# A change to a kernel

A Trainium2 kernel in raw Bass. Each change is traced through the code before it is run; then its result is given, and at the end why.

## The inputs

From the reference program:

~~~python
kernel_name = 'mk_gnn_resnorm_d4_gnn_r8_ff4a90'
~~~

The reference program's inputs, by name, type and shape:

~~~text
x: float32 [6250, 64]
src: int32 [206250]
dst: int32 [206250]
edge_attr_32: float32 [206250, 32]
edge_attr_64: float32 [206250, 64]
L0_gnn_Wq: float32 [64, 64]
L0_gnn_Wk: float32 [64, 64]
L0_gnn_Wv: float32 [64, 64]
L0_gnn_Wo: float32 [64, 64]
L1_gnn_W1n: float32 [64, 128]
L1_gnn_b1n: float32 [128]
L1_gnn_W2n: float32 [128, 64]
L1_gnn_b2n: float32 [64]
L1_gnn_W1e: float32 [32, 64]
L1_gnn_b1e: float32 [64]
L1_gnn_W2e: float32 [64, 64]
L1_gnn_b2e: float32 [64]
L1_gnn_res_w: float32 [1]
L1_gnn_dp_scale: float32 [1]
L1_gnn_gamma: float32 [64]
L1_gnn_beta: float32 [64]
L2_gnn_Wq: float32 [64, 64]
L2_gnn_Wk: float32 [64, 64]
L2_gnn_We: float32 [64, 64]
L2_gnn_Wv: float32 [64, 64]
L3_gnn_W1: float32 [64, 128]
L3_gnn_b1: float32 [128]
L3_gnn_W2: float32 [128, 64]
L3_gnn_b2: float32 [64]
~~~

## The kernel

This version passes the check below. Parts that the changes do not touch are left out, as marked.

~~~python
import concourse.bass as bass
from concourse import mybir
from contextlib import ExitStack
from types import SimpleNamespace
P = 128
GROUP = 8
CHUNK = 4
BIG = 1.0e30
SLOPE = 0.1
EPS = 1.0e-5
CHAIN2 = 4
def build_gnn(nc, x, src, dst, edge_attr_32, edge_attr_64,
              L0_gnn_Wq, L0_gnn_Wk, L0_gnn_Wv, L0_gnn_Wo,
              L1_gnn_W1n, L1_gnn_b1n, L1_gnn_W2n, L1_gnn_b2n, L1_gnn_W1e, L1_gnn_b1e,
              L1_gnn_W2e, L1_gnn_b2e, L1_gnn_res_w, L1_gnn_dp_scale, L1_gnn_gamma, L1_gnn_beta,
              L2_gnn_Wq, L2_gnn_Wk, L2_gnn_We, L2_gnn_Wv,
              L3_gnn_W1, L3_gnn_b1, L3_gnn_W2, L3_gnn_b2, out):
    f32, i32 = mybir.dt.float32, mybir.dt.int32
    ALU, ACT, AX = mybir.AluOpType, mybir.ActivationFunctionType, mybir.AxisListType.X
    N, D = x.shape
    E = src.shape[0]
    H = 4
    DH = D // H
    DE = edge_attr_32.shape[1]
    HID = L3_gnn_W1.shape[1]
    A = D + H
    TILES = -(-E // P)
    GROUPS = -(-TILES // GROUP)
    GROUPS += GROUPS % 2
    PAIRS = GROUPS // 2
    EG = GROUP * P
    LAST = GROUPS - 1
    TAIL_TILES = (E - LAST * EG) // P
    TAIL_ROWS = (E - LAST * EG) % P
    assert 0 < TAIL_TILES < GROUP and TAIL_ROWS
    CG = 7
    CHAINS = -(-GROUPS // CG)
    SG = CHAINS * CG
    LEN = CG * EG
    SP_ = H * CHAINS
    assert SP_ <= P
    NAT = -(-SG * GROUP // P)
    FULL = TILES - 1
    NODE_TILES = -(-(N + P) // P)
    NODE_TILES += -NODE_TILES % CHUNK
    CHUNKS = NODE_TILES // CHUNK
    NPAD = NODE_TILES * P
    NREM = N % P
    NFULL = N // P
    CD = CHUNK * D
    CP = CHUNK * P
    def dram(name, shape, dt=f32):
        return nc.dram_tensor(name, shape, dt, kind="Internal").ap()
# ... lines 54 to 66 left out
    with ctx:
        def sb(name, shape, dt=f32):
            return ctx.enter_context(nc.sbuf_tensor(name, shape, dt))
        def sem(name):
            return ctx.enter_context(nc.semaphore(name))
        def sems(prefix, names):
            return SimpleNamespace(**{n: sem(f"{prefix}_{n}") for n in names.split()})
        src_idx = sb("src_idx", [P, NAT * P], i32)
# ... lines 75 to 78 left out
        ident = sb("ident", [P, P])
# ... lines 80 to 84 left out
        w_2n = sb("w_2n", [HID, D])
        w_1e = sb("w_1e", [P, P // DE, 2 * D])
        w_2e = sb("w_2e", [P, D])
        w_nat = sb("w_nat", [D, 4 * D])
        w_2 = sb("w_2", [D, 3 * D])
        w_e = sb("w_e", [P, 2 * D])
        w_g1 = sb("w_g1", [D, HID])
        w_g2 = sb("w_g2", [HID, D])
        b_1n = sb("b_1n", [HID, 1])
        b_1e = sb("b_1e", [P, 1])
        b_g1 = sb("b_g1", [HID, 1])
        b_2n = sb("b_2n", [1, D])
        b_2e = sb("b_2e", [1, D])
        b_g2 = sb("b_g2", [P, D])
        gamma = sb("gamma", [P, D])
        beta = sb("beta", [P, D])
        gains = sb("gains", [P, 2])
        gain = sb("gain", [P, 1])
        index = sb("index", [P, 2, GROUP], i32)
        rows = sb("rows", [P, 2, GROUP, 2 * D])
        window = sb("window", [P, 2, GROUP, D])
        onehot = sb("onehot", [P, 2, GROUP, P])
        onehot_t = sb("onehot_t", [P, 2, GROUP, P])
        message = sb("message", [P, 2, GROUP, A])
        product = sb("product", [P, 2, GROUP, D])
        score = sb("score", [P, 2, H * GROUP])
        score_t = sb("score_t", [H * GROUP, 2, P])
        edge_in = sb("edge_in", [P, 2, GROUP, D])
        edge_t = sb("edge_t", [P, 2, 4, P])
        hidden_t = onehot_t
        big = sb("big", [P, 3 * (LEN + 2)])
        line_s = big[0:SP_, 0:LEN]
        line_d = big[0:SP_, LEN:2 * LEN + 2]
        line_r = big[0:SP_, 2 * LEN + 2:3 * LEN + 4]
        chain_cols = sb("chain_cols", [P, 8])
        chain_rows = sb("chain_rows", [1, 4, P])
        bank = [ctx.enter_context(nc.psum_tensor(f"bank{i}", [P, 2, 512], f32)) for i in range(4)]
        def banks(n, k=1):
            return bank[n // 2][:, n % 2, :] if k == 1 else bank[n // 2][:].rearrange("p a b -> p (a b)")
        block = ctx.enter_context(nc.Block())
        def gathers(name):
            return [sem(f"{name}_gathered{u}") for u in range(2)]
        filled = sem("filled")
        consts = sem("consts")
# ... lines 129 to 159 left out
        A0 = sems("scores", "index onehot onehot_ps onehot_t expanded product score score_ps score_t")
        A0.gathered, A0.window = gathers("scores"), [sem(f"scores_window{u}") for u in range(2)]
        A0.spilled, A0.stored = [sem(f"scores_v_out{u}") for u in range(2)], [sem(f"scores_out{u}") for u in range(2)]
# ... lines 163 to 165 left out
        B0.gathered, B0.edge = gathers("gated"), [sem(f"gated_edge{u}") for u in range(2)]
        C0 = sems("attend", "index onehot onehot_ps onehot_t expanded edge_ps edge_t edge_mm chain weights "
                            "message reduced added")
        C0.gathered, C0.window = gathers("attend"), [sem(f"attend_window{u}") for u in range(2)]
        C0.edge = [sem(f"attend_edge{u}") for u in range(2)]
        G0 = sems("gin_a", "index onehot reduced added")
        G0.gathered = gathers("gin_a")
        G1 = sems("gin_b", "index onehot reduced added")
        G1.gathered = gathers("gin_b")
        NATW = NAT * P
# ... lines 176 to 184 left out
        W = NODE_TILES * D
# ... lines 186 to 193 left out
        chunk_m = big[:, at + 3 * CP + 3 * CD:at + 3 * CP + 4 * CD].rearrange("p (t f) -> p t f", f=D)
# ... lines 195 to 197 left out
        stage_a = big[:, at + CD:at + CD + CP]
        assert at + CD + CP <= 3 * (LEN + 2)
        chunk_x = banks(0)[0:D, :]
        chunk_a = banks(1)[:, 0:CHUNK * A].rearrange("p (t f) -> p t f", f=A)
        chunk_u = banks(4)[:, :]
        chunk_v = banks(5)[:, 0:CD].rearrange("p (t f) -> p t f", f=D)
        def chunk_w(t):
            return bank[1][:, t // 2, (t % 2) * 3 * D:(t % 2 + 1) * 3 * D]
        def tiles(i):
            return bass.ds(i * CHUNK, CHUNK)
        def loop_pairs(eng, body):
            body(0, True, False)
            with eng.Fori(1, PAIRS - 1) as i:
                body(i, False, False)
            body(PAIRS - 1, False, True)
        def loop_chunks(eng, body):
            body(0, True)
            with eng.Fori(1, CHUNKS) as i:
                body(i, False)
        def heads(ap):
            return ap.rearrange("p t (h d) -> p t h d", h=H)
        def blocks_of(v):
            c = FULL // P
            yield (slice(0, P), slice(0, c), slice(0, P)), v[0:c * P * P].rearrange("(c p e) -> p c e", p=P, e=P)
            yield (slice(0, FULL - c * P), c, slice(0, P)), v[c * P * P:FULL * P].rearrange("(p e) -> p e", e=P)
            yield (slice(FULL - c * P, FULL - c * P + 1), c, slice(0, E - FULL * P)), v[FULL * P:E].rearrange("(p e) -> p e", p=1)
        def row_of(v):
            return v.rearrange("(a n) -> a n", a=1)
# ... lines 226 to 242 left out
        WEIGHTS_IN = 16 * len(weight_loads)
        GRAPH_IN = 16 * 6
        assert NFULL % CHUNK == 0
        NODES_IN = 16 * (NFULL // CHUNK + 1)
        LINES_OUT = 16 * (3 + SG - GROUPS)
        def store_tables(sp, K, parts):
            with sp.Fori(0, CHUNKS) as i:
                sp.wait_ge(K.proj, parts * (i + 1))
                if parts == 2:
                    sp.dma_start(kv_table.rearrange("(t p) f -> p t f", p=P)[:, tiles(i), :],
                                 chunk_p[:, :, 0:2 * D]).then_inc(K.table, 16)
                    sp.dma_start(q_table.rearrange("(t p) f -> p t f", p=P)[:, tiles(i), :],
                                 chunk_p[:, :, 2 * D:3 * D]).then_inc(K.table, 16)
                else:
                    sp.dma_start(xt_table.rearrange("(t p) f -> p t f", p=P)[:, tiles(i), :],
                                 chunk_p[:, :, 0:D]).then_inc(K.table, 16)
        def load_edges(sp, C, edges, g, u, first, tail):
            to = edge_in[:, u, :, :].rearrange("p k f -> p (k f)")[:, 0:GROUP * edges.shape[1]].rearrange(
                "p (k f) -> p k f", k=GROUP)
            if not first:
                sp.wait_ge(C.edge_ps, g - 1)
            if not tail:
                sp.dma_start(to, edges[bass.ds(g * EG, EG), :].rearrange("(k p) f -> p k f", p=P)).then_inc(C.edge[u], 16)
            else:
                at = LAST * EG
                sp.dma_start(to[:, 0:TAIL_TILES, :], edges[at:at + TAIL_TILES * P, :].rearrange(
                    "(k p) f -> p k f", p=P)).then_inc(C.edge[u], 16)
                sp.dma_start(to[0:TAIL_ROWS, TAIL_TILES, :], edges[at + TAIL_TILES * P:E, :]).then_inc(C.edge[u], 16)
        def edge_landed(i, tail):
            return 16 * (PAIRS - 1) + 32 if tail else 16 * (i + 1)
        def load_windows(sp, C, regs, edges):
            if C is A0:
                sp.wait_ge(K0.table, 32 * CHUNKS)
            else:
                sp.wait_ge(K2.table, 32 * CHUNKS)
            def body(i, first, last):
                for u in range(2):
                    g = 2 * i + u
                    if edges is not None:
                        load_edges(sp, C, edges, g, u, first, last and u == 1)
                    if not first:
                        sp.wait_ge(C.expanded, g - 1)
                        sp.nop()
                    sp.load(regs, starts[0:1, bass.ds(g * GROUP, GROUP)])
                    for k in range(GROUP):
                        at = sp.snap(regs[k], min_val=0, max_val=N - 1)
                        sp.dma_start(window[:, u, k, :], q_table[bass.ds(at, P), :]).then_inc(C.window[u], 16)
            loop_pairs(sp, body)
        def line_views(h):
            on = slice(h * CHAINS, (h + 1) * CHAINS)
            return (line_s[on, :].rearrange("c (g n) -> c g n", g=CG),
                    s_edges.rearrange("(c g) (h k) e -> h c g (k e)", g=CG, h=H)[h],
                    line_d[on, :],
                    line_r[on, 0:LEN].rearrange("c (g n) -> c g n", g=CG),
                    p_edges.rearrange("(c g) (h k) e -> h c g (k e)", g=CG, h=H)[h])
# ... lines 298 to 311 left out
        def values_dma(sp):
            for u in range(2):
                sp.wait_ge(A0.spilled[u], 16 * PAIRS)
            sp.wait_ge(probs_out, 16 * H)
            def body(i, first, last):
                for u in range(2):
                    g = 2 * i + u
                    if not first:
                        sp.wait_ge(A1.message, g - 1)
                    sp.dma_start(edge_in[:, u, :, :].rearrange("p k f -> p (k f)"),
                                 v_edges[bass.ds(g, 1)].rearrange("a p n -> (a p) n")).then_inc(A1.edge[u], 16)
                    sp.dma_start(score_t[:, u, :], p_edges[bass.ds(g, 1)].rearrange("a r e -> (a r) e")).then_inc(A1.probs[u], 16)
            loop_pairs(sp, body)
        def gated_dma(sp):
            loop_pairs(sp, lambda i, first, last: [
                load_edges(sp, B0, edge_attr_32, 2 * i + u, u, first, last and u == 1) for u in range(2)])
        def gathered_rows(u, width):
            return rows[:, u, :, :].rearrange("p k f -> p (k f)")[:, 0:GROUP * width].rearrange("p (k f) -> p k f", k=GROUP)
        def gather(pool, C, table, width, users):
            def body(i, first, last):
                for u in range(2):
                    g = 2 * i + u
                    if not first:
                        for s, n in users:
                            if isinstance(s, list):
                                pool.wait_ge(s[u], n * i)
                            else:
                                pool.wait_ge(s, n * (g - 1))
                    nc.gpsimd.tensor_copy(index[:, u, :], src_idx[:, bass.ds(g * GROUP, GROUP)]).then_inc(C.index, 1)
                    pool.wait_ge(C.index, g + 1)
                    pool.wait_ge(consts, 4)
                    for k in range(GROUP):
                        pool.indirect_dma_start(gathered_rows(u, width)[:, k, :], None, table,
                                                bass.IndirectOffsetOnAxis(index[:, u, k:k + 1], 0)
                                                ).then_inc(C.gathered[u], 16)
            loop_pairs(pool, body)
        def landed(i):
            return 16 * GROUP * (i + 1)
        def stage_nodes(act, K, i, first):
            if not first:
                act.wait_ge(K.xt_ps, i)
            nc.scalar.copy(stage_x, nodes[:, tiles(i), :]).then_inc(K.staged, 1)
        def stage_sums(act, O, i, first, width):
            if not first:
                act.wait_ge(O.acc_ps, i)
            nc.scalar.copy(stage_a[0:width, :], acc[0:width, bass.ds(i * CP, CP)]).then_inc(O.staged, 1)
        def stage_act(act, O, C, width):
            act.wait_ge(C.added, GROUP * GROUPS)
            loop_chunks(act, lambda i, first: stage_sums(act, O, i, first, width))
        def square_root(act, n):
            act.wait_ge(variance, n)
            nc.scalar.activation(stats[:, 1, :], stats[:, 1, :], ACT.Sqrt).then_inc(root, 1)
        def copy_projections(act, K, parts):
            def body(i, first):
                stage_nodes(act, K, i, first)
                act.wait_ge(K.xt_ps, i + 1)
                nc.scalar.copy(chunk_t, chunk_x).then_inc(K.xt, 1)
                act.wait_ge(K.proj_ps, i + 1)
                if not first:
                    act.wait_ge(K.table, 16 * parts * i)
                nc.scalar.copy(chunk_p[:, 0:2, :], bank[1][:, 0, 0:6 * D].rearrange("p (t f) -> p t f", t=2)).then_inc(K.proj, 1)
                nc.scalar.copy(chunk_p[:, 2:4, :], bank[1][:, 1, 0:6 * D].rearrange("p (t f) -> p t f", t=2)).then_inc(K.proj, 1)
            loop_chunks(act, body)
        def scores_act(act):
            def body(i, first, last):
                for u in range(2):
                    g = 2 * i + u
                    act.wait_ge(A0.onehot_ps, g + 1)
                    if not first:
                        act.wait_ge(A0.expanded, g - 1)
                    nc.scalar.copy(onehot_t[:, u, :, :], bank[u][:].rearrange("p a (k j) -> p (a k) j", j=P)
                                   ).then_inc(A0.onehot_t, 1)
                    act.wait_ge(A0.gathered[u], landed(i))
                    act.dma_start(v_edges[bass.ds(g, 1)].rearrange("a p (k f) -> (a p) k f", k=GROUP),
                                  rows[:, u, :, D:2 * D]).then_inc(A0.spilled[u], 16)
                    act.wait_ge(A0.score_ps, g + 1)
                    if not first:
                        act.wait_ge(A0.stored[u], 16 * i)
                    nc.scalar.mul(score_t[:, u, :], bank[3][0:H * GROUP, u, 0:P], DH ** -0.5).then_inc(A0.score_t, 1)
                    act.wait_ge(A0.score_t, g + 1)
                    act.dma_start(s_edges[bass.ds(g, 1)].rearrange("a r e -> (a r) e"), score_t[:, u, :]
                                  ).then_inc(A0.stored[u], 16)
            loop_pairs(act, body)
        def mixed_act(act):
            act.wait_ge(A1.added, GROUP * GROUPS)
            def body(i, first):
                stage_sums(act, O0, i, first, A)
                act.wait_ge(O0.mixed_ps, i + 1)
                if not first:
                    act.wait_ge(O0.proj_ps, i)
                nc.scalar.copy(chunk_t, chunk_x).then_inc(O0.mixed_t, 1)
            loop_chunks(act, body)
        def mlp_act(act):
            act.wait_ge(normed, 1)
            def body(i, first):
                stage_nodes(act, K1, i, first)
                act.wait_ge(K1.xt_ps, i + 1)
                nc.scalar.copy(chunk_t, chunk_x).then_inc(K1.xt, 1)
                act.wait_ge(K1.hid_ps, i + 1)
                if not first:
                    act.wait_ge(K1.leaky, i)
                nc.scalar.activation(chunk_h, chunk_u, ACT.Identity, bias=b_1n[:, 0:1]).then_inc(K1.hid, 1)
                act.wait_ge(K1.proj_ps, i + 1)
                if not first:
                    act.wait_ge(K1.table, 16 * i)
                nc.scalar.copy(chunk_p[:, :, 0:D], chunk_v).then_inc(K1.proj, 1)
            loop_chunks(act, body)
        def gated_act(act):
            def body(i, first, last):
                for u in range(2):
                    g = 2 * i + u
                    act.wait_ge(B0.edge_ps, g + 1)
                    if not first:
                        act.wait_ge(B0.hid_ps, g - 1)
                    nc.scalar.copy(edge_t[:, u, 0:2, :], bank[2][:, 0, 0:2 * P].rearrange("p (m e) -> p m e", m=2)
                                   ).then_inc(B0.edge_t, 1)
                    act.wait_ge(B0.hid_ps, g + 1)
                    if not first:
                        act.wait_ge(B0.edge_mm, g - 1)
                    hid = bank[1][:].rearrange("p a (k e) -> p (a k) e", e=P)
                    nc.scalar.activation(hidden_t[0:D, u, :, :], hid[0:D], ACT.Identity, bias=b_1e[0:D, 0:1]
                                         ).then_inc(B0.hid, 1)
                    nc.scalar.activation(hidden_t[D:P, u, :, :], hid[D:P], ACT.Relu, bias=b_1e[D:P, 0:1]
                                         ).then_inc(B0.hid, 1)
            loop_pairs(act, body)
        def attend_act(act):
            def body(i, first, last):
                for u in range(2):
                    g = 2 * i + u
                    act.wait_ge(C0.onehot_ps, g + 1)
                    if not first:
                        act.wait_ge(C0.expanded, g - 1)
                        act.wait_ge(C0.edge_mm, g - 1)
                    nc.scalar.copy(onehot_t[:, u, :, :], bank[1][:].rearrange("p a (k j) -> p (a k) j", j=P)
                                   ).then_inc(C0.onehot_t, 1)
                    act.wait_ge(C0.edge_ps, g + 1)
                    nc.scalar.copy(edge_t[:, u, :, :], bank[3][:, 0, :].rearrange("p (m e) -> p m e", m=4)
                                   ).then_inc(C0.edge_t, 1)
                    act.wait_ge(C0.chain, CHAIN2 * (g + 1))
                    if not first:
                        act.wait_ge(C0.reduced, g - 1)
                    nc.scalar.activation(message[:, u, :, D:A], score[:, u, :].rearrange("p (k h) -> p k h", h=H),
                                         ACT.Exp, scale=DH ** -0.5).then_inc(C0.weights, 1)
            loop_pairs(act, body)
        def gin_act(act):
            act.wait_ge(G0.added, GROUP * GROUPS)
            def body(i, first):
                stage_nodes(act, M3, i, first)
                act.wait_ge(M3.hid_ps, i + 1)
                nc.scalar.activation(chunk_h, chunk_u, ACT.Relu, bias=b_g1[:, 0:1]).then_inc(M3.hid, 1)
                act.wait_ge(M3.proj_ps, i + 1)
                nc.scalar.copy(mix[:, tiles(i), :], chunk_v).then_inc(M3.proj, 1)
            loop_chunks(act, body)
        def turn_nodes(pe, i, K):
            pe.wait_ge(K.staged, i + 1)
            pe.wait_ge(consts, 4)
            for t in range(CHUNK):
                last = nc.tensor.transpose(chunk_x[:, t * P:(t + 1) * P],
                                           stage_x[:, t, :], ident[:])
            last.then_inc(K.xt_ps, 1)
        def project(pe, K, w):
            def body(i, first):
                if not first:
                    pe.wait_ge(K.xt, i)
                turn_nodes(pe, i, K)
                pe.wait_ge(K.xt, i + 1)
                if not first:
                    pe.wait_ge(K.proj, 2 * i)
                for t in range(CHUNK):
                    last = nc.tensor.matmul(chunk_w(t), chunk_t[:, t * P:(t + 1) * P], w[:], start=True, stop=True)
                last.then_inc(K.proj_ps, 1)
            loop_chunks(pe, body)
        def expand(C, u, to):
            for k in range(GROUP):
                last = nc.tensor.matmul(to[:, k * D:(k + 1) * D], onehot_t[:, u, k, :], window[:, u, k, :],
                                        start=True, stop=True)
            last.then_inc(C.expanded, 1)
        def turn_onehots(C, u, to):
            for k in range(GROUP):
                last = nc.tensor.transpose(to[:, k // 4, k % 4 * P:(k % 4 + 1) * P], onehot[:, u, k, :], ident[:])
            last.then_inc(C.onehot_ps, 1)
        def reduce(C, u, to, width, of):
            for k in range(GROUP):
                last = nc.tensor.matmul(to[0:width, k // 4, k % 4 * P:(k % 4 + 1) * P], of(k), onehot[:, u, k, :],
                                        start=True, stop=True)
            last.then_inc(C.reduced, 1)
        def scores_pe(pe):
            pe.wait_ge(K0.proj, 2 * CHUNKS)
            def body(i, first, last):
                for u in range(2):
                    g = 2 * i + u
                    pe.wait_ge(A0.onehot, g + 1)
                    if not first:
                        pe.wait_ge(A0.onehot_t, g - 1)
                    pe.wait_ge(consts, 4)
                    turn_onehots(A0, u, bank[u])
                    pe.wait_ge(A0.onehot_t, g + 1)
                    pe.wait_ge(A0.window[u], landed(i))
                    if not first:
                        pe.wait_ge(A0.product, g - 1)
                    expand(A0, u, bank[2][:, u, :])
                    pe.wait_ge(A0.score, g + 1)
                    if not first:
                        pe.wait_ge(A0.score_t, g - 1)
                    pe.wait_ge(consts, 4)
                    nc.tensor.transpose(bank[3][0:H * GROUP, u, 0:P], score[:, u, :], ident[:]).then_inc(A0.score_ps, 1)
            loop_pairs(pe, body)
        def chains_pe(pe):
            for n in range(2):
                pe.wait_ge(chains_dve, 2 * n + 1)
                for m in range(2):
                    last = nc.tensor.transpose(banks(0)[0:1, m * P:m * P + SP_], chain_cols[0:SP_, 4 * n + m:4 * n + m + 1],
                                               ident[0:SP_, 0:SP_])
                last.then_inc(chains_ps, 1)
                pe.wait_ge(chains_dve, 2 * n + 2)
                nc.tensor.transpose(banks(1)[0:SP_, 0:1], chain_rows[0:1, 2, n:n + SP_],
                                    ident[0:1, 0:1]).then_inc(chains_ps, 1)
        def values_pe(pe):
            def body(i, first, last):
                for u in range(2):
                    g = 2 * i + u
                    pe.wait_ge(A1.probs[u], 16 * (i + 1))
                    if not first:
                        pe.wait_ge(A1.message, g - 1)
                    pe.wait_ge(consts, 4)
                    nc.tensor.transpose(bank[3][:, u, 0:H * GROUP], score_t[:, u, :], ident[0:H * GROUP, 0:H * GROUP]
                                        ).then_inc(A1.weights_ps, 1)
                    pe.wait_ge(A1.message, g + 1)
                    if not first:
                        pe.wait_ge(A1.added, GROUP * (g - 1))
                    reduce(A1, u, bank[u], A, lambda k: message[:, u, k, :])
            loop_pairs(pe, body)
        def turn_sums(pe, O, C, width):
            def body(i, first):
                if not first:
                    pe.wait_ge(O.mixed if O is O2 else O.added, i)
                turn_chunk_sums(pe, i, O, width)
            loop_chunks(pe, body)
        def turn_chunk_sums(pe, i, O, width):
            pe.wait_ge(O.staged, i + 1)
            pe.wait_ge(consts, 4)
            for t in range(CHUNK):
                last = nc.tensor.transpose(chunk_a[:, t, 0:width], stage_a[0:width, t * P:(t + 1) * P],
                                           ident[0:width, 0:width])
            last.then_inc(O.acc_ps, 1)
        def mix_out_pe(pe):
            def body(i, first):
                if not first:
                    pe.wait_ge(O0.mixed, i)
                turn_chunk_sums(pe, i, O0, A)
                pe.wait_ge(O0.mixed, i + 1)
                if not first:
                    pe.wait_ge(O0.mixed_t, i)
                pe.wait_ge(consts, 4)
                for t in range(CHUNK):
                    last = nc.tensor.transpose(chunk_x[:, t * P:(t + 1) * P], chunk_m[:, t, :], ident[:])
                last.then_inc(O0.mixed_ps, 1)
                pe.wait_ge(O0.mixed_t, i + 1)
                if not first:
                    pe.wait_ge(O0.added, i)
                for t in range(CHUNK):
                    last = nc.tensor.matmul(chunk_v[:, t, :], chunk_t[:, t * P:(t + 1) * P], w_o[:], start=True, stop=True)
                last.then_inc(O0.proj_ps, 1)
            loop_chunks(pe, body)
        def mlp_pe(pe):
            pe.wait_ge(normed, 1)
            def body(i, first):
                if not first:
                    pe.wait_ge(K1.xt, i)
                turn_nodes(pe, i, K1)
                pe.wait_ge(K1.xt, i + 1)
                if not first:
                    pe.wait_ge(K1.hid, i)
                nc.tensor.matmul(chunk_u, w_1n[:], chunk_t, start=True, stop=True).then_inc(K1.hid_ps, 1)
                pe.wait_ge(K1.leaky, i + 1)
                if not first:
                    pe.wait_ge(K1.proj, i)
                for t in range(CHUNK):
                    nc.tensor.matmul(chunk_v[:, t, :], chunk_l[:, t * P:(t + 1) * P], w_2n[:], start=True, stop=False)
                    last = nc.tensor.matmul(chunk_v[:, t, :], ones[:], b_2n[:], start=False, stop=True)
                last.then_inc(K1.proj_ps, 1)
            loop_chunks(pe, body)
        def gated_pe(pe):
            pe.wait_ge(w_scaled, 2)
            pe.wait_ge(K1.proj, CHUNKS)
            def body(i, first, last_pair):
                for u in range(2):
                    g = 2 * i + u
                    pe.wait_ge(B0.edge[u], edge_landed(i, last_pair and u == 1))
                    if not (first and u == 0):
                        pe.wait_ge(B0.edge_t, g)
                    flat = edge_in[:, u, :, :].rearrange("p k f -> p (k f)")
                    for m in range(2):
                        last = nc.tensor.transpose(bank[2][:, 0, m * P:(m + 1) * P], flat[:, m * P:(m + 1) * P], ident[:])
                    last.then_inc(B0.edge_ps, 1)
                    if not (first and u == 0):
                        reduce_last(pe, B0, g, 1 - u, bank[3 * (1 - u)], D, lambda k: message[:, 1 - u, k, 0:D], first)
                    pe.wait_ge(B0.edge_t, g + 1)
                    if not (first and u == 0):
                        pe.wait_ge(B0.hid, 2 * g)
                    for k in range(GROUP):
                        last = nc.tensor.matmul(bank[1][:, k // 4, k % 4 * P:(k % 4 + 1) * P], w_1e[:, k % (P // DE), :],
                                                edge_t[:, u, k * DE // P, :], start=True, stop=True)
                    last.then_inc(B0.hid_ps, 1)
                    pe.wait_ge(B0.hid, 2 * (g + 1))
                    if not (first and u == 0):
                        pe.wait_ge(B0.message, g)
                    for k in range(GROUP):
                        to = bank[2][:, 1, k * D:(k + 1) * D]
                        nc.tensor.matmul(to, hidden_t[:, u, k, :], w_2e[:], start=True, stop=False)
                        last = nc.tensor.matmul(to, ones[:], b_2e[:], start=False, stop=True)
                    last.then_inc(B0.edge_mm, 1)
            loop_pairs(pe, body)
            pe.wait_ge(B0.message, GROUPS)
            pe.wait_ge(B0.added, GROUP * (GROUPS - 2))
            reduce(B0, 1, bank[3], D, lambda k: message[:, 1, k, 0:D])
        def reduce_last(pe, C, g, v, to, width, of, no_wait):
            pe.wait_ge(C.message, g)
            if not no_wait:
                pe.wait_ge(C.added, GROUP * (g - 2) + 1)
            reduce(C, v, to, width, of)
        def attend_pe(pe):
            pe.wait_ge(K2.proj, 2 * CHUNKS)
            def body(i, first, last_pair):
                for u in range(2):
                    g = 2 * i + u
                    start = first and u == 0
                    pe.wait_ge(C0.onehot, g + 1)
                    if not start:
                        pe.wait_ge(C0.onehot_t, g)
                    turn_onehots(C0, u, bank[1])
                    pe.wait_ge(C0.edge[u], edge_landed(i, last_pair and u == 1))
                    if not start:
                        pe.wait_ge(C0.edge_t, g)
                    for m in range(4):
                        last = nc.tensor.transpose(bank[3][:, 0, m * P:(m + 1) * P],
                                                   edge_in[:, u, 2 * m:2 * m + 2, :].rearrange("p k f -> p (k f)"), ident[:])
                    last.then_inc(C0.edge_ps, 1)
                    if not start:
                        pe.wait_ge(C0.message, g)
                        if not (first and u == 1):
                            pe.wait_ge(C0.added, GROUP * (g - 1))
                        reduce(C0, 1 - u, bank[0], A, lambda k: message[:, 1 - u, k, :])
                    pe.wait_ge(C0.onehot_t, g + 1)
                    pe.wait_ge(C0.window[u], landed(i))
                    if not start:
                        pe.wait_ge(C0.chain, CHAIN2 * g)
                    expand(C0, u, bank[2][:, 0, :])
                    pe.wait_ge(C0.edge_t, g + 1)
                    for m in range(GROUP // 2):
                        last = nc.tensor.matmul(bank[2][:, 1, m * 2 * D:(m + 1) * 2 * D], edge_t[:, u, m, :], w_e[:],
                                                start=True, stop=True)
                    last.then_inc(C0.edge_mm, 1)
            loop_pairs(pe, body)
            pe.wait_ge(C0.message, GROUPS)
            pe.wait_ge(C0.added, GROUP * (GROUPS - 1))
            reduce(C0, 1, bank[0], A, lambda k: message[:, 1, k, :])
        def gin_pe(pe, G):
            def body(i, first, last):
                for u in range(2):
                    g = 2 * i + u
                    pe.wait_ge(G.onehot, g + 1)
                    pe.wait_ge(G.gathered[u], landed(i))
                    if not first:
                        pe.wait_ge(G.added, GROUP * (g - 1))
                    reduce(G, u, bank[u], D, lambda k: gathered_rows(u, D)[:, k, :])
            loop_pairs(pe, body)
        def gin_mid_pe(pe):
            def body(i, first):
                if not first:
                    pe.wait_ge(M3.sum, i)
                turn_nodes(pe, i, M3)
                pe.wait_ge(M3.sum, i + 1)
                if not first:
                    pe.wait_ge(M3.hid, i)
                nc.tensor.matmul(chunk_u, w_g1[:], chunk_t, start=True, stop=True).then_inc(M3.hid_ps, 1)
                pe.wait_ge(M3.hid, i + 1)
                if not first:
                    pe.wait_ge(M3.proj, i)
                for t in range(CHUNK):
                    last = nc.tensor.matmul(chunk_v[:, t, :], chunk_h[:, t * P:(t + 1) * P], w_g2[:], start=True, stop=True)
                last.then_inc(M3.proj_ps, 1)
            loop_chunks(pe, body)
        def clear_sums():
            nc.vector.memset(acc[:], 0.0).then_inc(zeroed, 1)
        roots = [0]
        def layer_norm(dve, v, link, signal):
# ... lines 699 to 711 left out
            else:
                link(last)
        def quotients(dve, O, i, first, to, eps):
            if not first:
                dve.wait_ge(O.mixed_ps if O is O0 else O.mixed, i)
            nc.vector.tensor_scalar_add(chunk_d, chunk_a[:, :, D:A], eps).then_inc(O.den, 1)
            dve.wait_ge(O.den, 2 * i + 1)
            nc.vector.reciprocal(chunk_d, chunk_d).then_inc(O.den, 1)
            dve.wait_ge(O.den, 2 * i + 2)
            nc.vector.tensor_tensor(heads(to), heads(chunk_a[:, :, 0:D]), chunk_d.unsqueeze(3).to_broadcast([P, CHUNK, H, DH]),
                                    ALU.mult).then_inc(O.mixed, 1)
        def one_hots(dve, C, g, u):
            nc.vector.tensor_tensor(onehot[:, u, :, :], iota[:].unsqueeze(1).to_broadcast([P, GROUP, P]),
                                    dst_rel[:, bass.ds(g * GROUP, GROUP)].unsqueeze(2).to_broadcast([P, GROUP, P]),
                                    ALU.is_equal).then_inc(C.onehot, 1)
        def add_sums(dve, C, g, ps, width, regs, first):
            dve.wait_ge(C.reduced, g + 1)
            dve.load(regs, starts[0:1, bass.ds(g * GROUP, GROUP)])
            for k in range(GROUP):
                at = dve.snap(regs[k], min_val=0, max_val=N - 1)
                if not (first and k == 0):
                    dve.wait_ge(C.added, g * GROUP + k)
                to = acc[0:width, bass.ds(at, P)]
                nc.vector.tensor_tensor(to, to, ps[0:width, k // 4, k % 4 * P:(k % 4 + 1) * P], ALU.add).then_inc(C.added, 1)
        def weighted(dve, u, values):
            return nc.vector.tensor_tensor(heads(message[:, u, :, 0:D]), heads(values),
                                           message[:, u, :, D:A].unsqueeze(3).to_broadcast([P, GROUP, H, DH]), ALU.mult)
        def scores_dve(dve):
            def body(i, first, last):
                for u in range(2):
                    g = 2 * i + u
                    if not first:
                        dve.wait_ge(A0.onehot_ps, g - 1)
                    one_hots(dve, A0, g, u)
                    dve.wait_ge(A0.expanded, g + 1)
                    dve.wait_ge(A0.gathered[u], landed(i))
                    if not first:
                        dve.wait_ge(A0.score, g - 1)
                    nc.vector.tensor_tensor(product[:, u, :, :], rows[:, u, :, 0:D],
                                            bank[2][:, u, :].rearrange("p (k f) -> p k f", k=GROUP), ALU.mult
                                            ).then_inc(A0.product, 1)
                    dve.wait_ge(A0.product, g + 1)
                    if not first:
                        dve.wait_ge(A0.score_ps, g - 1)
                    nc.vector.tensor_reduce(score[:, u, :].rearrange("p (h k) -> p k h", h=H),
                                            heads(product[:, u, :, :]), AX, ALU.add).then_inc(A0.score, 1)
            loop_pairs(dve, body)
        def maxima_dve(dve, link):
# ... lines 760 to 790 left out
            def body(i, first, last):
                for u in range(2):
                    g = 2 * i + u
                    if not first:
                        dve.wait_ge(A1.reduced, g - 1)
                    one_hots(dve, A1, g, u)
                    dve.wait_ge(A1.weights_ps, g + 1)
                    nc.vector.tensor_copy(message[:, u, :, D:A], bank[3][:, u, 0:H * GROUP].rearrange("p (h k) -> p k h", h=H)
                                          ).then_inc(A1.weights, 1)
                    dve.wait_ge(A1.weights, g + 1)
                    dve.wait_ge(A1.edge[u], 16 * (i + 1))
                    weighted(dve, u, edge_in[:, u, :, :]).then_inc(A1.message, 1)
                    if not (first and u == 0):
                        add_sums(dve, A1, g - 1, bank[1 - u], A, regs, first and u == 1)
            loop_pairs(dve, body)
            add_sums(dve, A1, GROUPS - 1, bank[1], A, regs, False)
        def gated_dve(dve, regs):
            dve.wait_ge(zeroed, 2)
            def body(i, first, last):
                for u in range(2):
                    g = 2 * i + u
                    if not first:
                        dve.wait_ge(B0.reduced, g - 1)
                    one_hots(dve, B0, g, u)
                    if not (first and u == 0):
                        add_sums(dve, B0, g - 1, bank[3 * (1 - u)], D, regs, first and u == 1)
                    dve.wait_ge(B0.edge_mm, g + 1)
                    dve.wait_ge(B0.gathered[u], landed(i))
                    nc.vector.tensor_tensor(message[:, u, :, 0:D], gathered_rows(u, D),
                                            bank[2][:, 1, :].rearrange("p (k f) -> p k f", k=GROUP), ALU.mult
                                            ).then_inc(B0.message, 1)
            loop_pairs(dve, body)
            add_sums(dve, B0, GROUPS - 1, bank[3], D, regs, False)
        def attend_dve(dve, regs):
            dve.wait_ge(zeroed, 3)
            def body(i, first, last):
                for u in range(2):
                    g = 2 * i + u
                    if not first:
                        dve.wait_ge(C0.reduced, g - 1)
                    one_hots(dve, C0, g, u)
                    if not (first and u == 0):
                        add_sums(dve, C0, g - 1, bank[0], A, regs, first and u == 1)
                    dve.wait_ge(C0.expanded, g + 1)
                    dve.wait_ge(C0.gathered[u], landed(i))
                    qd = bank[2][:, 0, :].rearrange("p (k f) -> p k f", k=GROUP)
                    ee = bank[2][:, 1, :].rearrange("p (k f) -> p k f", k=GROUP)
                    nc.vector.tensor_tensor(product[:, u, :, :], rows[:, u, :, 0:D], qd, ALU.mult).then_inc(C0.chain, 1)
                    dve.wait_ge(C0.chain, CHAIN2 * g + 1)
                    dve.wait_ge(C0.edge_mm, g + 1)
                    nc.vector.tensor_tensor(product[:, u, :, :], product[:, u, :, :], ee, ALU.mult).then_inc(C0.chain, 1)
                    dve.wait_ge(C0.chain, CHAIN2 * g + 2)
                    if not first:
                        dve.wait_ge(C0.weights, g - 1)
                    nc.vector.tensor_reduce(score[:, u, :].rearrange("p (k h) -> p k h", h=H),
                                            heads(product[:, u, :, :]), AX, ALU.add).then_inc(C0.chain, 1)
                    dve.wait_ge(C0.chain, CHAIN2 * g + 3)
                    nc.vector.tensor_scalar(score[:, u, :], score[:, u, :], 5.0 * DH ** 0.5, -5.0 * DH ** 0.5,
                                            ALU.min, ALU.max).then_inc(C0.chain, 1)
                    dve.wait_ge(C0.weights, g + 1)
                    weighted(dve, u, rows[:, u, :, D:2 * D]).then_inc(C0.message, 1)
            loop_pairs(dve, body)
            add_sums(dve, C0, GROUPS - 1, bank[0], A, regs, False)
        def gin_dve(dve, G, regs):
            dve.wait_ge(zeroed, 4 if G is G0 else 5)
            def body(i, first, last):
                for u in range(2):
                    g = 2 * i + u
                    if not first:
                        dve.wait_ge(G.reduced, g - 1)
                    one_hots(dve, G, g, u)
                    if not (first and u == 0):
                        add_sums(dve, G, g - 1, bank[1 - u], D, regs, first and u == 1)
            loop_pairs(dve, body)
            add_sums(dve, G, GROUPS - 1, bank[1], D, regs, False)
        @block.sync
        def _(sp):
# ... lines 868 to 875 left out
            for to, v in weight_loads:
                sp.dma_start(to, v).then_inc(weights_in, 16)
            sp.wait_ge(graph_cast, 2)
            sp.dma_start(dst_line[0:1, 0:P], minus).then_inc(lines_out, 16)
            sp.dma_start(dst_line[0:1, P:P + NAT * P * P].rearrange("a (c p e) -> (a p) c e", p=P, e=P), flt_dst).then_inc(lines_out, 16)
            sp.dma_start(start_line.rearrange("c p -> p c"), start_i, allow_slow_non_contiguous=True).then_inc(lines_out, 16)
            for g in range(GROUPS, SG):
                sp.dma_start(s_edges[g], blank).then_inc(lines_out, 16)
# ... lines 884 to 903 left out
        @block.gpsimd
        def _(pool):
            nc.gpsimd.memset(ones[:], 1.0).then_inc(consts, 1)
            nc.gpsimd.memset(ident[:], 0.0).then_inc(consts, 1)
            nc.gpsimd.iota(iota[:], pattern=[[1, P]], base=0, channel_multiplier=0,
                           allow_small_or_imprecise_dtypes=True).then_inc(consts, 1)
            pool.wait_ge(consts, 3)
            nc.gpsimd.affine_select(out=ident[:], in_=ident[:], compare_op=ALU.not_equal, fill=1.0, base=0,
                                    pattern=[[-1, P]], channel_multiplier=1).then_inc(consts, 1)
            pool.wait_ge(graph_out, 2)
            pool.wait_ge(K0.table, 32 * CHUNKS)
            gather(pool, A0, kv_table, 2 * D, [(A0.product, 1), (A0.spilled, 16)])
            pool.wait_ge(K1.table, 16 * CHUNKS)
            gather(pool, B0, xt_table, D, [(B0.message, 1)])
            pool.wait_ge(K2.table, 32 * CHUNKS)
# ... lines 919 to 994 left out
            def link(ins):
                steps[0] += 1
                ins.then_inc(norm, 1)
                dve.wait_ge(norm, steps[0])
# ... lines 999 to 1023 left out
            def mixed(i, first):
                dve.wait_ge(O0.acc_ps, i + 1)
                quotients(dve, O0, i, first, chunk_m, 1e-9)
                dve.wait_ge(O0.proj_ps, i + 1)
                nc.vector.tensor_tensor(nodes[:, tiles(i), :], nodes[:, tiles(i), :], chunk_v, ALU.add).then_inc(O0.added, 1)
# ... lines 1029 to 1032 left out
            def leaky(i, first):
                dve.wait_ge(K1.hid, i + 1)
                if not first:
                    dve.wait_ge(K1.proj_ps, i)
                nc.vector.scalar_tensor_tensor(chunk_l, chunk_h, SLOPE, chunk_h, ALU.mult, ALU.max).then_inc(K1.leaky, 1)
            loop_chunks(dve, leaky)
            gated_dve(dve, regs)
            def gated_out(i, first):
                dve.wait_ge(O1.acc_ps, i + 1)
                nc.vector.scalar_tensor_tensor(mix[:, tiles(i), :], chunk_a[:, :, 0:D], gain[:, 0:1],
                                               nodes[:, tiles(i), :], ALU.mult, ALU.add).then_inc(O1.added, 1)
# ... lines 1044 to 1052 left out
            def attend_out(i, first):
                dve.wait_ge(O2.acc_ps, i + 1)
                quotients(dve, O2, i, first, mix[:, tiles(i), :], 1e-6)
# ... lines 1056 to 1061 left out
            def gin_sum(i, first):
                dve.wait_ge(M3.xt_ps, i + 1)
                if not first:
                    dve.wait_ge(M3.hid_ps, i)
                nc.vector.tensor_tensor(chunk_t, chunk_x, acc[0:D, bass.ds(i * CP, CP)], ALU.add).then_inc(M3.sum, 1)
# ... lines 1067 to 1070 left out
            def gin_out(i, first):
                dve.wait_ge(O3.acc_ps, i + 1)
                nc.vector.tensor_tensor(mix[:, tiles(i), :], mix[:, tiles(i), :], chunk_a[:, :, 0:D], ALU.add).then_inc(O3.added, 1)
# ... lines 1074 to 1078 left out
_INS = ["x", "src", "dst", "edge_attr_32", "edge_attr_64",
# ... lines 1080 to 1084 left out
def kernel(**inputs):
# ... lines 1086 to 1091 left out
    for name in _INS:
        a = _np.ascontiguousarray(inputs[name])
        arrays[f"in_{name}_dram"] = a
        args.append(nc.dram_tensor(f"in_{name}_dram", a.shape, _mybir.dt.from_np(a.dtype), kind="ExternalInput").ap())
    shape = tuple(inputs["x"].shape)
    args.append(nc.dram_tensor("out_0_dram", shape, _mybir.dt.float32, kind="ExternalOutput").ap())
# ... lines 1098 to 1101 left out
~~~

## The check

Each version is built for the chip and then run in the instruction-level simulator with its race detector on. The run must end, and the outputs must be finite and agree with the reference within bounds. A version can fail by a data race, a semaphore race, a deadlock, NaN or inf, wrong values, a read of memory that it has not written, or a refusal by the build. The simulator fills memory that was never written with NaN and refuses most reads of bytes that still belong to an earlier tile. The race detector takes semaphore waits and drains, with what follows from them, as order. Queue order serves between TensorE's matmuls and transposes, except in the row-tile case below; on another engine it does not order a compute instruction's write after an earlier compute instruction's read, whatever the distance. It also counts as data races, when nothing orders them, two engines on one PSUM bank and 32-partition quadrant, reads included; two matmuls from different row tiles of one tiling mode into one bank and quadrant; and two Pool instructions in which different Q7 cores both read or both write the same 16 partitions, the cores being counted from each operand's start partition. A wait on an engine's compute instruction covers its earlier compute instructions. Most reads of SBUF or PSUM bytes last written under another tensor's name are refused, padding included.

## Change 1, to the kernel above

~~~diff
--- before.py
+++ after.py
@@ -328,6 +328,7 @@
         def gathered_rows(u, width):
             return rows[:, u, :, :].rearrange("p k f -> p (k f)")[:, 0:GROUP * width].rearrange("p (k f) -> p k f", k=GROUP)
         def gather(pool, C, table, width, users):
+            nc.gpsimd.tensor_copy(index[:, 0, :], src_idx[:, 0:GROUP]).then_inc(C.index, 1)
             def body(i, first, last):
                 for u in range(2):
                     g = 2 * i + u
@@ -337,9 +338,10 @@
                                 pool.wait_ge(s[u], n * i)
                             else:
                                 pool.wait_ge(s, n * (g - 1))
-                    nc.gpsimd.tensor_copy(index[:, u, :], src_idx[:, bass.ds(g * GROUP, GROUP)]).then_inc(C.index, 1)
                     pool.wait_ge(C.index, g + 1)
-                    pool.wait_ge(consts, 4)
+                    if not (last and u == 1):
+                        nc.gpsimd.tensor_copy(index[:, 1 - u, :], src_idx[:, bass.ds((g + 1) * GROUP, GROUP)]
+                                              ).then_inc(C.index, 1)
                     for k in range(GROUP):
                         pool.indirect_dma_start(gathered_rows(u, width)[:, k, :], None, table,
                                                 bass.IndirectOffsetOnAxis(index[:, u, k:k + 1], 0)
@@ -462,11 +464,12 @@
                 act.wait_ge(M3.proj_ps, i + 1)
                 nc.scalar.copy(mix[:, tiles(i), :], chunk_v).then_inc(M3.proj, 1)
             loop_chunks(act, body)
+        def turned(to, of, eye):
+            return nc.tensor.matmul(to, of, eye, start=True, stop=True)
         def turn_nodes(pe, i, K):
             pe.wait_ge(K.staged, i + 1)
-            pe.wait_ge(consts, 4)
             for t in range(CHUNK):
-                last = nc.tensor.transpose(chunk_x[:, t * P:(t + 1) * P],
+                last = turned(chunk_x[:, t * P:(t + 1) * P],
                                            stage_x[:, t, :], ident[:])
             last.then_inc(K.xt_ps, 1)
         def project(pe, K, w):
@@ -503,7 +506,6 @@
                     pe.wait_ge(A0.onehot, g + 1)
                     if not first:
                         pe.wait_ge(A0.onehot_t, g - 1)
-                    pe.wait_ge(consts, 4)
                     turn_onehots(A0, u, bank[u])
                     pe.wait_ge(A0.onehot_t, g + 1)
                     pe.wait_ge(A0.window[u], landed(i))
@@ -513,8 +515,7 @@
                     pe.wait_ge(A0.score, g + 1)
                     if not first:
                         pe.wait_ge(A0.score_t, g - 1)
-                    pe.wait_ge(consts, 4)
-                    nc.tensor.transpose(bank[3][0:H * GROUP, u, 0:P], score[:, u, :], ident[:]).then_inc(A0.score_ps, 1)
+                    turned(bank[3][0:H * GROUP, u, 0:P], score[:, u, :], ident[:]).then_inc(A0.score_ps, 1)
             loop_pairs(pe, body)
         def chains_pe(pe):
             for n in range(2):
@@ -533,8 +534,7 @@
                     pe.wait_ge(A1.probs[u], 16 * (i + 1))
                     if not first:
                         pe.wait_ge(A1.message, g - 1)
-                    pe.wait_ge(consts, 4)
-                    nc.tensor.transpose(bank[3][:, u, 0:H * GROUP], score_t[:, u, :], ident[0:H * GROUP, 0:H * GROUP]
+                    turned(bank[3][:, u, 0:H * GROUP], score_t[:, u, :], ident[0:H * GROUP, 0:H * GROUP]
                                         ).then_inc(A1.weights_ps, 1)
                     pe.wait_ge(A1.message, g + 1)
                     if not first:
@@ -549,9 +549,8 @@
             loop_chunks(pe, body)
         def turn_chunk_sums(pe, i, O, width):
             pe.wait_ge(O.staged, i + 1)
-            pe.wait_ge(consts, 4)
             for t in range(CHUNK):
-                last = nc.tensor.transpose(chunk_a[:, t, 0:width], stage_a[0:width, t * P:(t + 1) * P],
+                last = turned(chunk_a[:, t, 0:width], stage_a[0:width, t * P:(t + 1) * P],
                                            ident[0:width, 0:width])
             last.then_inc(O.acc_ps, 1)
         def mix_out_pe(pe):
@@ -562,9 +561,8 @@
                 pe.wait_ge(O0.mixed, i + 1)
                 if not first:
                     pe.wait_ge(O0.mixed_t, i)
-                pe.wait_ge(consts, 4)
                 for t in range(CHUNK):
-                    last = nc.tensor.transpose(chunk_x[:, t * P:(t + 1) * P], chunk_m[:, t, :], ident[:])
+                    last = turned(chunk_x[:, t * P:(t + 1) * P], chunk_m[:, t, :], ident[:])
                 last.then_inc(O0.mixed_ps, 1)
                 pe.wait_ge(O0.mixed_t, i + 1)
                 if not first:
~~~

### Trace

1. The hunks, in order.
 - `gather`, head: a new Pool `tensor_copy` fills `index[:, 0, :]` from `src_idx[:, 0:GROUP]` and adds 1 to `C.index`.
 - `gather`, body: the copy for group g is gone. After `pool.wait_ge(C.index, g + 1)` a copy for group g+1 goes into `index[:, 1 - u, :]`, except in the last group. Pool's `consts` wait is gone.
 - New helper `turned`: a matmul with start and stop true. `turn_nodes` uses it into `chunk_x` (bank 0) and loses its `consts` wait.
 - `scores_pe`: two `consts` waits removed; the score transpose becomes `turned` into `bank[3][0:32, u, 0:P]`.
 - `values_pe`: `consts` wait removed; `turned` into `bank[3][:, u, 0:32]`.
 - `turn_chunk_sums`: `consts` wait removed; `turned` into `chunk_a` (bank 1).
 - `mix_out_pe`: second `consts` wait removed; `turned` into `chunk_x`.

2. Counts of `C.index`. The head copy gives 1. Body g=0 waits 1, then copies group 1 and gives 2. Body g=1 waits 2, then gives 3. In the middle, i=5, u=0, g=10 waits 11 and its copy gives 12. The last body, g=GROUPS-1, waits GROUPS and copies nothing. The total is 1 + (GROUPS-1) = GROUPS, so every wait is met. The increments all come from Pool, and the copy that raises the count to g+2 is issued after the wait for g+1. No deadlock and no ambiguous count. The largest source slice is group GROUPS-1, the same upper bound as before.

3. Does the data of group g reach its own DMAs? Slot u for group g is written in body g-1, since 1-(1-u)=u, and body g waits `C.index >= g + 1` before `bass.IndirectOffsetOnAxis(index[:, u, k:k + 1], 0)`. The first trip takes slot 0 from the head copy. Read after write is ordered by that wait.

4. Does the copy for g+1 overwrite a slot still being read? It writes slot 1-u, which the eight indirect DMAs of group g-1 read. The trips by hand, for `A0`:
 - g=0: wait index 1; copy group 1 into slot 1; eight DMAs read slot 0 and increment `A0.gathered[0]`.
 - g=1: `first` is true, so the users loop is skipped; wait index 2; copy group 2 into slot 0; eight DMAs read slot 1.
 Between the slot 0 reads of g=0 and the slot 0 write in g=1 stands only `pool.wait_ge(C.index, g + 1)` with value 2. That value comes from the copy for group 1, issued before the eight DMAs of g=0. A wait on it covers earlier Pool work, not the DMAs behind it. Nothing on this path waits for `A0.gathered[0]`.

5. Do the middle trips close it through `users`? At i=5, u=0, g=10, Pool waits `A0.product >= 9`, which is the product of group 8. That product waited `A0.gathered[0]` at `landed(4)`. The other user is `A0.spilled[0] >= 16*5`, also groups of parity 0 up to 8. The new copy then writes slot 1, read by the DMAs of group 9 on `A0.gathered[1]`. Nothing waited on reaches group 9. The old copy wrote slot 0, last read by group 8, which these waits do cover. The copy has therefore moved one group ahead of the protection it had.

6. Could queue order on Pool serve? If the offset read is charged to the DMA, a wait on the completion semaphore or an explicit drain has to order it: the Trainium skill's DMA page says to wait for the full increment when one access depends on an earlier DMA. If it is charged to Pool, which runs descriptor generation in software, the check states that queue order outside TensorE does not order a write after an earlier read. The wait of step 4 covers neither case. The write and the earlier reads touch the same bytes, `index[:, 0, :]`, on all 128 partitions. This is an unordered write after read in every `gather` call, first at g=1 of `A0`.

7. Does the head copy of a later gather collide with the previous gather's last DMAs? For `B0`, Pool first waits `K1.table` at 16*CHUNKS. That table follows `normed`, which follows the sums of the first layer built from the gathered rows. The head copy is ordered after those reads.

8. Is `ident` ordered for the PE without the `consts` waits? Pool writes `ident` by `memset` and `affine_select`, the latter giving count 4. In `turn_nodes` the remaining wait is `pe.wait_ge(K.staged, i + 1)`, raised by an ACT copy of `nodes`, which has no printed tie to Pool's `affine_select`. The first user of `turn_nodes` is `project` for `K0`. The PE block's opening lines are left out and may hold a `consts` wait, so this is a possible second race and not a settled one.

9. Once K0 has finished, is `ident` still in question later? `scores_pe` waits `A0.onehot`, and then uses results of gathers. Pool issues those DMAs after `pool.wait_ge(K0.table, ...)`, without waiting for count 4 any longer. `turn_onehots` at g=0 reads `ident` before any wait on `A0.gathered`, so it too depends on the left-out opening. `w_scaled` and the rest come later and change nothing.

10. Is `turned` the same value as the transpose? The TensorE page of the Trainium skill gives `lhsT.T @ rhs` for a matmul and `in.T @ identity` for the transpose. `stage_x[:, t, :]` is [128, D], giving [D, 128]. `stage_a[0:width, ...]` is [width, 128] against `ident[0:width, 0:width]`, giving [128, width]. `score` [128, 32] gives [32, 128], and `score_t` [32, 128] gives [128, 32]. The shapes fit their destinations and the output is fp32.

11. Do the start flags hurt? Each `turned` is a complete group with start true, writing its own columns. Clearing the bits of the bank leaves the neighbours' data in place, and no accumulation is open in banks 0 and 1 or in `bank[3]` at these points: `mlp_pe` closes each pair in bank 5 before the next. A zero times NaN could spread where a transpose might not; the staged rows are nodes and sums, and sums start from `memset(acc[:], 0.0)`. The loading of the padded `nodes` rows is left out, so no NaN follows from the printed lines.

12. Weighing. The index overwrite is present on every schedule, because no semaphore path exists between the g=0 gathers and the group 2 copy. It needs no rare timing for a detector that goes by waits. The `ident` question, if its wait is missing, is of the same class and earlier in time. Wrong gathers would be the consequence on a real schedule, but the missing order comes first. The forecast is a data race, on `index` with certainty in the printed code and possibly on `ident` before it.

Verdict before the run: it fails with a data race (chance of passing: 5 in 100).

### Result

The version failed with a data race.

~~~text
RaceCondition: Single-core race (core 0)
WRITE(index) without proper synchronization with prior op READ(index) that updates scores_gathered0 to 16, but this WRITE only waited on scores_gathered0 >= 0.
Prior Instruction I-1090 :  PL DMACopy out=[dt.float32@rows_set:[[2048, 128], [1, 128]]] in=[dt.float32@kv_table_set:[[128, 6656], [1, 128]], dt.int32@index_set:[[16, 128], [1, 1]], R[Pool_last_index_1088]] queue=qPoolDynamic mode=Copy oob_is_err=True cce_op=AluOpType.bypass single_packet=False ant_dge_precooked=False  update:S[scores_gathered0]+=16
Current Instruction I-1113 :  PL TensorCopy wait:S[scores_index]>=2 out=[dt.int32@index_set:[[16, 128], [1, 8]]] in=[dt.int32@src_idx_set+16:[[1664, 128], [1, 8]]]  update:S[scores_index]++1
~~~

## Trying a fix

Step 4 found it: I-1113 is the group 2 copy at g=1, waiting `scores_index` >= 2; I-1090 is a slot 0 gather that raises `scores_gathered0` to 16. Before refilling slot 1-u, Pool must wait for all eight gathers of group g-1, in every `gather` call.

~~~diff
--- before.py
+++ after.py
@@ -341,4 +341,6 @@
                     pool.wait_ge(C.index, g + 1)
                     if not (last and u == 1):
+                        if not (first and u == 0):
+                            pool.wait_ge(C.gathered[1 - u], 16 * GROUP * (i + u))
                         nc.gpsimd.tensor_copy(index[:, 1 - u, :], src_idx[:, bass.ds((g + 1) * GROUP, GROUP)]
                                               ).then_inc(C.index, 1)
~~~

At g=1 the wait is `gathered[0]` >= 128, all eight gathers; at g=10 it is `gathered[1]` >= 640, groups 1 to 9 of that parity. Each counted DMA is already issued, and later increments come after the wait, so neither deadlock nor semaphore race should follow. The remaining risk is `ident` without its `consts` waits. Its first reads precede `K0.table` and so the reported gather, yet no race was raised there, which makes an omitted opening wait likely. Chance of passing: 88 in 100.

The patched version passed the check.

The pass confirms that the index overwrite was the fault and that the added wait cures it in the simulator; the patched version was not run on a chip. It adds more order than needed: standing before group g's DMAs, the wait also holds them until group g-1's have landed, so that overlap is given up. The one-ahead index copy stays. The opening wait for `ident` was a guess at left-out lines.

## Why change 1 failed

By the check's rule, a wait or an explicit drain has to order this write after the earlier read, and Pool queue order does not. In `A0`, the kernel before the change wrote slot `u` after `users` waits that covered its last readers, group g-2; the attend and gin `users` are left out. Harm on a chip is unclear: the Trainium skill has Q7 cores build these descriptors, and nothing printed here fixes when the offsets are read.

The trace in hindsight. The forecast was right, by the true cause. Step 4 decided it, naming the slot 0 write at g=1 with wait value 2; steps 5 and 6 extended it. Step 8's `ident` doubt rested on left-out lines: the failing run reports no `ident` race, although the K0 projection comes earlier. The patched version also lacks those `consts` waits and passes, so the check raised nothing against their removal; which left-out line orders `ident`, if one does, is not printed, and nothing is settled for a chip. The pass also leaves step 11's NaN concern without effect in the simulator. Step 12 goes too far in saying that wrong gathers would be the consequence on a real schedule: that depends on when the offsets are read, which nothing printed fixes.

To carry over. When a write into a reused slot, such as this index copy, is moved one group ahead, recount which group last read the slot it overwrites and whether any wait, directly or through a consumer, reaches the end of those reads, including on the first trips where the waits are skipped.
